# Self-attention, cross-attention and gated top-8 memory lookup over 32 batches

A Trainium2 kernel in raw Bass, and a series of changes to it. Each change is traced through the code, then its result is given.

The kernel runs four streams per batch: A (self-attention), X (cross-attention), F (routing and top-8 search) and G (gather and weighted sum), each one batch behind the stream before it. `pipeline` makes every engine walk the same `ORDER` list, with three trips unrolled at the start, a `Fori` in the middle and unrolled trips at the end. The Tensor engine fills PSUM banks as numbered jobs, and the Scalar and Vector engines drain them; `full` and `drained` semaphores, one pair per bank, order the refills by count. Inside the Vector engine `mark` and `settle` order dependent steps through one `steps` semaphore per stream. A closing loop reloads base and aggregate rows through a ring of four buffers laid over the weights, combines them with the gate and stores the output.

## The inputs

The reference program's inputs, by name, type and shape:

~~~text
x: float32 [32, 224, 512]
ctx_1024: float32 [32, 750, 512]
L0_attn_Wq: float32 [512, 512]
L0_attn_Wk: float32 [512, 512]
L0_attn_Wv: float32 [512, 512]
L0_attn_Wff: float32 [512, 512]
L0_attn_bff: float32 [512]
L0_xattn_Wk: float32 [512, 512]
L0_xattn_Wv: float32 [512, 512]
L0_xattn_bv: float32 [512]
L0_xattn_Wq: float32 [512, 512]
L0_xattn_bq: float32 [512]
L0_xattn_Wo: float32 [512, 512]
L0_xattn_bo: float32 [512]
L0_ffn_q_proj_w: float32 [128, 512]
L0_ffn_router_w: float32 [48, 128]
L0_ffn_aux_keys: float32 [2048, 128]
L0_ffn_aux_values: float32 [2048, 512]
L0_ffn_reliability_mask: float32 [2048]
L0_ffn_unc_w1: float32 [128, 512]
L0_ffn_unc_b1: float32 [128]
L0_ffn_unc_w2: float32 [1, 128]
L0_ffn_unc_b2: float32 [1]
L0_ffn_gate_w1: float32 []
L0_ffn_gate_bias: float32 []
~~~

## The kernel

This version passes the check below. Parts that the changes do not touch are left out, as marked.

~~~python
from contextlib import ExitStack
import concourse.bass as bass
from concourse import mybir
F32 = mybir.dt.float32
I32 = mybir.dt.int32
U32 = mybir.dt.uint32
ALU = mybir.AluOpType
ACT = mybir.ActivationFunctionType
AX_X = mybir.AxisListType.X
AX_XY = mybir.AxisListType.XY
P = 128
B, S, D = 32, 224, 512
C = D // P
T, R = 2, S // 2
H = 16
DH = D // H
HB = P // DH
NB = H // HB
UNITS = NB * T
SK = 750
KC = 6
KP = SK // KC
HK = SK // 2
N, K8, RD = 2048, 8, 48
BOT = 128
BANK = 512
EPS = 1e-5
RSQRT_SEED = 1597463007.0
A_BANKS, X_BANKS, F_BANKS = 4, 2, 2
A_JOBS, X_JOBS, F_JOBS = 52, 24, 12
A_XT, A_QK, A_V, A_OT, A_FF = 0, 2, 6, 48, 50
def a_scores(u):
    return 8 + 2 * u if u < 2 else 14 + 5 * (u - 2)
def a_probs(u):
    return (12, 16, 21, 26, 31, 36, 41, 44)[u]
def a_mixed(u):
    return (18, 23, 28, 33, 38, 43, 46, 47)[u]
X_C0, X_XT, X_C1, X_G, X_S, X_P, X_U, X_M = 0, 4, 6, 10, 12, 16, 20, 22
F_XT, F_R, F_L, F_S = 0, 2, 3, 4
ORDER = (
    ("X", "norm", 0), ("F", "norm", 0), ("X", "ctx", 0), ("A", "norm", 0), ("X", "turn", 0),
    ("X", "ctx", 1), ("F", "turn", 0), ("X", "query", 0), ("G", "sum", 0), ("A", "turn", 0),
    ("F", "route", 0), ("A", "qk", 0), ("X", "score", 0), ("A", "value", 0), ("X", "score", 1),
    ("A", "score", 0), ("X", "prob", 0), ("A", "unit", 0), ("X", "prob", 1), ("A", "unit", 1),
    ("X", "mix", 0), ("A", "unit", 2), ("F", "learn", 0), ("A", "unit", 3), ("F", "score", 0),
    ("X", "out", 0), ("A", "unit", 4), ("F", "top", 0), ("A", "unit", 5), ("G", "sum", 1),
    ("A", "unit", 6), ("F", "score", 1), ("A", "unit", 7), ("A", "unit", 8), ("F", "top", 1),
    ("A", "turn_out", 0), ("A", "out", 0),
)
A_STEPS, X_STEPS, F_STEPS, G_STEPS = 21, 15, 18, 18
def build(nc, x, ctx, attn_wq, attn_wk, attn_wv, attn_wff, attn_bff, x_wk, x_wv, x_bv, x_wq, x_bq,
          x_wo, x_bo, q_proj_w, router_w, aux_keys, aux_values, mask, unc_w1, unc_b1, unc_w2,
          unc_b2, gate_w1, gate_bias, out):
    stack = ExitStack()
    with stack:
        def sb(name, shape, dt=F32):
            return stack.enter_context(nc.sbuf_tensor(name, shape, dt))
        def sem(name):
            return stack.enter_context(nc.semaphore(name))
        base_dram = nc.dram_tensor("base_scratch", [B, S, D], F32).ap()
        agg_dram = nc.dram_tensor("agg_scratch", [B, S, D], F32).ap()
        wqT, wkT, wvT, wffT, m1, m2 = (
            sb(n, [P, C, D]) for n in ("wqT", "wkT", "wvT", "wffT", "m1", "m2"))
        rkT = sb("rkT", [RD + 1, N])
        routeT = sb("routeT", [P, C, RD])
        unc1T = sb("unc1T", [P, C, BOT])
        rwT = sb("rwT", [P, RD])
# ... lines 68 to 103 left out
        sc = sb("sc", [P, N])
        top = sb("top", [R, T, K8])
        ntop = sb("ntop", [R, T])
        idx = sb("idx", [R, T, K8], U32)
# ... lines 108 to 123 left out
        psA = stack.enter_context(nc.psum_tensor("psA", [P, A_BANKS, BANK], F32))
        psX = stack.enter_context(nc.psum_tensor("psX", [P, X_BANKS, BANK], F32))
        psF = stack.enter_context(nc.psum_tensor("psF", [P, F_BANKS, BANK], F32))
# ... lines 127 to 131 left out
        setup_loaded = [sem(f"setup_loaded{k}") for k in range(4)]
        setup_full, setup_drained = sem("setup_full"), sem("setup_drained")
        const_step, const_ready = sem("const_step"), sem("const_ready")
        small_step = sem("small_step")
        waited = sem("waited")
        x_loaded, ctx_loaded = sem("x_loaded"), sem("ctx_loaded")
        xa_normed, xa_biased = sem("xa_normed"), sem("xa_biased")
        x1_normed, x1_biased = sem("x1_normed"), sem("x1_biased")
        x2_normed, base_ready, base_stored = sem("x2_normed"), sem("base_ready"), sem("base_stored")
        a_maxed, x_maxed = sem("a_maxed"), sem("x_maxed")
        sc_searched, top_ready, top_exped = sem("sc_searched"), sem("top_ready"), sem("top_exped")
        gathered, agg_ready, agg_stored = sem("gathered"), sem("agg_ready"), sem("agg_stored")
        steps = {s: sem(f"dve_step_{s}") for s in "AXFG"}
        log_done, mean_full = sem("log_done"), sem("mean_full")
        tail_step, gate_ready = sem("tail_step"), sem("gate_ready")
        logit_done, clip_ready = sem("logit_done"), sem("clip_ready")
        def wait(eng, s, value):
            if not (isinstance(value, int) and value <= 0):
                eng.wait_ge(s, value)
        def apart(eng):
            eng.sem_inc(waited, 1)
        def bank(s, j):
            return ps[s][:, j % banks[s], :]
        def nth(s, j, b):
            return jobs[s] // banks[s] * b + j // banks[s]
        def wait_free(eng, s, j, b):
            wait(eng, drained[s][j % banks[s]], nth(s, j, b))
        def wait_full(eng, s, j, b):
            wait(eng, full[s][j % banks[s]], nth(s, j, b) + 1)
        def wait_drained(eng, s, j, b):
            wait(eng, drained[s][j % banks[s]], nth(s, j, b) + 1)
        def pipeline(eng, step):
            def iteration(i):
                batch = {"A": i, "X": i - 1, "F": i - 2, "G": i - 3}
                for s, name, arg in ORDER:
                    b = batch[s]
                    outside = isinstance(b, int) and not 0 <= b < B
                    if (s, name) in step and not outside:
                        step[s, name](b, arg)
            for i in range(3):
                iteration(i)
            with eng.Fori(3, B - 1) as i:
                iteration(i)
            for i in range(B - 1, B + 3):
                iteration(i)
        def row(t, b):
            return t[b, :, :] if isinstance(b, int) else t[bass.ds(b, 1), :, :].rearrange("a s d -> (a s) d")
        def tiles(a):
            return a.rearrange("(t r) d -> r t d", r=R)
        def columns(a, b):
            return a[:, T * b:T * b + T] if isinstance(b, int) else a[:, bass.ds(T * b, T)]
# ... lines 183 to 189 left out
        SMALL = 10
        bv_rows = uT[:, :, 0:R]
        ring = [(w[0:R, 0:T, :], w[0:R, T:2 * T, :]) for w in (wqT, wkT, wvT, wffT)]
        RING = len(ring)
        tail_loaded = [sem(f"tail_loaded{k}") for k in range(RING)]
        tail_added = [sem(f"tail_added{k}") for k in range(RING)]
        tail_stored = [sem(f"tail_stored{k}") for k in range(RING)]
        block = stack.enter_context(nc.Block())
        @block.sync
        def _(sp):
            def rows(w):
                return w.rearrange("(c p) d -> p c d", p=P)
            def small(dst, src):
                sp.dma_start(dst, src).then_inc(setup_loaded[3], 16)
            for k, w in enumerate((attn_wq, attn_wk, attn_wv, attn_wff)):
                sp.dma_start(st[k], rows(w)).then_inc(setup_loaded[0], 16)
            with nc.allow_non_contiguous_dma(reason="bias columns, once"):
                small(bvc[:, :], x_bv.rearrange("(c p) -> p c", p=P))
                small(bqc[:, :], x_bq.rearrange("(c p) -> p c", p=P))
                small(b1c[:, :], unc_b1.rearrange("(p a) -> p a", a=1))
                small(w2c[:, :], unc_w2.rearrange("a p -> p a"))
            small(bff[:, :], attn_bff.partition_broadcast(R))
            small(cb[:, :], x_bo.partition_broadcast(R))
            small(b2c[:, :], unc_b2.partition_broadcast(R))
            small(gwc[:, :], gate_w1.partition_broadcast(R))
            small(gbc[:, :], gate_bias.partition_broadcast(R))
            small(rkT[RD:RD + 1, :], mask.rearrange("(a n) -> a n", a=1))
            sp.dma_start(xa[:, :, :], tiles(row(x, 0))).then_inc(x_loaded, 16)
            sp.wait_ge(setup_drained, ROUND1)
            for k, w in enumerate((x_wo, x_wv, x_wq, x_wk)):
                sp.dma_start(st[k], rows(w)).then_inc(setup_loaded[1], 16)
            sp.wait_ge(setup_drained, ROUND2)
            sp.dma_start(keys, aux_keys.rearrange("(c p) d -> p c d", p=P)).then_inc(setup_loaded[2], 16)
            sp.dma_start(qw, q_proj_w).then_inc(setup_loaded[2], 16)
            sp.dma_start(uw1, unc_w1).then_inc(setup_loaded[2], 16)
            sp.dma_start(rw, router_w).then_inc(setup_loaded[2], 16)
            sp.wait_ge(setup_drained, ROUND3)
            sp.dma_start(cxv, row(ctx, 0).rearrange("(p j) d -> p j d", j=KC)).then_inc(ctx_loaded, 16)
            def next_ctx(b, _):
                if isinstance(b, int) and b == B - 1:
                    return
                wait_full(sp, "X", X_U + 1, b)
                sp.dma_start(cxv, row(ctx, b + 1).rearrange("(p j) d -> p j d", j=KC)).then_inc(ctx_loaded, 16)
            def next_x(b, _):
                if isinstance(b, int) and b == B - 1:
                    return
                wait_drained(sp, "A", A_FF + 1, b)
                sp.dma_start(xa[:, :, :], tiles(row(x, b + 1))).then_inc(x_loaded, 16)
            def store_base(b, _):
                sp.wait_ge(base_ready, b + 1)
                sp.dma_start(tiles(row(base_dram, b)), x2[:, :, :]).then_inc(base_stored, 16)
            def store_agg(b, t):
                sp.wait_ge(agg_ready, T * b + t + 1)
                sp.dma_start(tiles(row(agg_dram, b))[:, t, :], agg[:, :]).then_inc(agg_stored, 16)
            pipeline(sp, {("X", "mix"): next_ctx, ("A", "out"): next_x, ("F", "norm"): store_base,
                          ("G", "sum"): store_agg})
            sp.wait_ge(base_stored, 16 * B)
            sp.wait_ge(agg_stored, 16 * T * B)
            with sp.Fori(0, B // RING) as q:
                for k, (base_t, agg_t) in enumerate(ring):
                    sp.wait_ge(tail_stored[k], 16 * q)
                    sp.dma_start(base_t, tiles(row(base_dram, RING * q + k))).then_inc(tail_loaded[k], 16)
                    sp.dma_start(agg_t, tiles(row(agg_dram, RING * q + k))).then_inc(tail_loaded[k], 16)
        @block.gpsimd
        def _(pool):
            nc.gpsimd.memset(ident[:, :], 0.0).then_inc(const_step, 1)
            nc.gpsimd.memset(qmask[:, :], float(D) ** -0.5).then_inc(const_step, 1)
            nc.gpsimd.memset(ones[:, :], 1.0)
            nc.gpsimd.memset(va[:, :, :, :], 1.0)
            nc.gpsimd.memset(rqT[:, :], 1.0)
            pool.wait_ge(const_step, 2)
            nc.gpsimd.affine_select(out=ident[:, :], in_=ident[:, :], compare_op=ALU.not_equal, fill=1.0,
                                    base=0, pattern=[[-1, P]], channel_multiplier=1)
            nc.gpsimd.affine_select(out=qmask[:, :], in_=qmask[:, :], compare_op=ALU.is_ge, fill=0.0,
                                    base=0, pattern=[[-DH, HB]], channel_multiplier=1).then_inc(const_step, 1)
            pool.wait_ge(const_step, 3)
            nc.gpsimd.affine_select(out=qmask[:, :], in_=qmask[:, :], compare_op=ALU.is_ge, fill=0.0,
                                    base=DH - 1, pattern=[[DH, HB]], channel_multiplier=-1).then_inc(const_ready, 1)
            def bias_x(b, _):
                pool.wait_ge(xa_normed, b + 1)
                nc.gpsimd.tensor_tensor(xa[:, :, :], xa[:, :, :], bff[:, :].unsqueeze(1).to_broadcast([R, T, D]),
                                        ALU.add).then_inc(xa_biased, 1)
            def bias_x1(b, _):
                pool.wait_ge(x1_normed, b + 1)
                nc.gpsimd.tensor_tensor(x1[:, :, :], x1[:, :, :], cb[:, :].unsqueeze(1).to_broadcast([R, T, D]),
                                        ALU.add).then_inc(x1_biased, 1)
            def add_base(b, _):
                pool.wait_ge(x2_normed, b + 1)
                nc.gpsimd.tensor_tensor(x2[:, :, :], x2[:, :, :], xnf[:, :, :], ALU.add).then_inc(base_ready, 1)
            def gather(b, t):
                pool.wait_ge(sc_searched, T * b + t + 1)
                wait(pool, agg_ready, T * b + t)
                apart(pool)
                for k in range(K8):
                    pool.indirect_dma_start(vgv[:, k, :], None, aux_values,
                                            bass.IndirectOffsetOnAxis(ap=idx[:, t, k:k + 1], axis=0)).then_inc(gathered, 16)
            pool.wait_ge(setup_loaded[3], 16 * SMALL)
            pool.wait_ge(setup_drained, ROUND3)
            pipeline(pool, {("A", "norm"): bias_x, ("X", "norm"): bias_x1, ("F", "norm"): add_base,
                            ("G", "sum"): lambda b, t: gather(b, 1) if t == 0 else None,
                            ("F", "top"): lambda b, t: gather(b, 0) if t == 0 else None})
        @block.scalar
        def _(act):
            def copy_out(s, j, b, dst, src):
                wait_full(act, s, j, b)
                nc.scalar.copy(dst, src).then_inc(drained[s][j % banks[s]], 1)
            def turn(s, first, dst):
                def step(b, _):
                    for j in range(2):
                        copy_out(s, first + j, b, dst[:, 2 * j:2 * j + 2, :],
                                 bank(s, first + j)[:, 0:2 * S].rearrange("p (c s) -> p c s", c=2))
                return step
            def value(b, _):
                for t in range(T):
                    copy_out("A", A_V + t, b, va[:, t, :, 0:DH],
                             bank("A", A_V + t)[0:R, :].rearrange("p (h d) -> p h d", h=H))
            def exp_scores(b, u):
                if u >= 2:
                    wait_full(act, "A", a_probs(u - 2) + 1, b)
                for j in range(2):
                    job = a_scores(u) + j
                    act.wait_ge(a_maxed, 2 * UNITS * b + 2 * u + j + 1)
                    for h in (2 * j, 2 * j + 1):
                        last = nc.scalar.activation(pa[:, u % 2, h, :], bank("A", job)[0:R, (h % 2) * S:(h % 2 + 1) * S],
                                                    ACT.Exp, bias=nmax[:, u % 2, h:h + 1])
                    last.then_inc(drained["A"][job % A_BANKS], 1)
            def unit(b, u):
                if u + 1 < UNITS:
                    exp_scores(b, u + 1)
            def ctx_turned(b, part):
                for q in (4 * part, 4 * part + 2):
                    j = (X_C0 if part == 0 else X_C1) + q % 4
                    copy_out("X", j, b, cxTv[:, q // 2, 0:HK], bank("X", j)[:, 0:HK])
            def query(b, _):
                for j in range(2):
                    wait_full(act, "X", X_G + j, b)
                    for k in range(2):
                        c = 2 * j + k
                        last = nc.scalar.activation(gT[:, c, :], bank("X", X_G + j)[:, k * S:(k + 1) * S],
                                                    ACT.Identity, bias=gb[:, c:c + 1])
                    last.then_inc(drained["X"][(X_G + j) % X_BANKS], 1)
            def x_exp(b, t):
                act.wait_ge(x_maxed, T * b + t + 1)
                for j in range(2):
                    job = X_S + 2 * t + j
                    nc.scalar.activation(px[:, t, j * HK:(j + 1) * HK], bank("X", job)[0:R, 0:HK], ACT.Exp,
                                         bias=xmax[:, t:t + 1], accum_out=xsum[:, t, j:j + 1])\
                        .then_inc(drained["X"][job % X_BANKS], 1)
            def route(b, _):
                wait_full(act, "F", F_R, b)
                nc.scalar.copy(rqT[0:RD, :], bank("F", F_R)[0:RD, 0:S])
                nc.scalar.activation(h1[:, :], bank("F", F_R)[:, S:2 * S], ACT.Gelu, bias=b1c[:, 0:1])\
                    .then_inc(drained["F"][F_R % F_BANKS], 1)
            def f_score(b, t):
                wait(act, sc_searched, T * b + t)
                for n in range(4):
                    j = F_S + 4 * t + n
                    copy_out("F", j, b, sc[0:R, n * BANK:(n + 1) * BANK], bank("F", j)[0:R, :])
            def f_top(b, t):
                act.wait_ge(top_ready, T * b + t + 1)
                wait(act, agg_ready, T * (b - 1) + t + 1)
                nc.scalar.activation(wt[:, t, :], top[:, t, :], ACT.Exp, bias=ntop[:, t:t + 1],
                                     accum_out=wsum[:, t:t + 1]).then_inc(top_exped, 1)
            act.wait_ge(setup_loaded[3], 16 * SMALL)
            act.wait_ge(setup_drained, ROUND3)
            act.wait_ge(const_ready, 1)
            pipeline(act, {("A", "turn"): turn("A", A_XT, xnaT), ("A", "turn_out"): turn("A", A_OT, xnaT),
                           ("X", "turn"): turn("X", X_XT, xnxT), ("X", "mix"): turn("X", X_U, uT),
                           ("F", "turn"): turn("F", F_XT, xnfT), ("A", "value"): value,
                           ("A", "score"): exp_scores, ("A", "unit"): unit, ("X", "ctx"): ctx_turned,
                           ("X", "query"): query, ("X", "score"): x_exp, ("F", "route"): route,
                           ("F", "score"): f_score, ("F", "top"): f_top})
            act.wait_ge(steps["F"], F_STEPS * B)
            nc.scalar.activation(var_all[:, :], var_all[:, :], ACT.Ln, bias=1.0, accum_out=lsum[:, :])\
# ... lines 364 to 367 left out
            nc.scalar.activation(gate[:, :], gate[:, :], ACT.Sigmoid, scale=gwc[:, 0:1], bias=gbc[:, 0:1])\
                .then_inc(gate_ready, 1)
            with act.Fori(0, B // RING) as q:
                for k, (base_t, _) in enumerate(ring):
                    act.wait_ge(tail_added[k], q + 1)
                    act.dma_start(tiles(row(out, RING * q + k)), base_t).then_inc(tail_stored[k], 16)
            for k in range(RING):
                act.wait_ge(tail_stored[k], 16 * (B // RING))
        @block.vector
        def _(dve):
            count = {}
            def mark(s, ins):
                ins.then_inc(steps[s], 1)
                count[s] += 1
            def settle(s, b):
                dve.wait_ge(steps[s], per_batch[s] * b + count[s])
            per_batch = {"A": A_STEPS, "X": X_STEPS, "F": F_STEPS, "G": G_STEPS}
            def norm(s, b, src, dst, normed):
                count[s] = 0
                for t in range(T):
                    last = nc.vector.bn_stats(stats[s][:, t, :], src[:, t, :])
                mark(s, last)
                settle(s, b)
                apart(dve)
                for t in range(T):
                    last = nc.vector.bn_aggr(mv[s][:, t, :], stats[s][:, t, :])
                mark(s, last)
                settle(s, b)
                mark(s, nc.vector.tensor_scalar(ve[s][:, :], mv[s][:, :, 1], EPS, None, ALU.add))
                settle(s, b)
                mark(s, nc.vector.tensor_scalar(rstd[s][:, :].bitcast(I32), ve[s][:, :].bitcast(I32), -0.5, RSQRT_SEED,
                                                ALU.mult, ALU.add))
                for _ in range(3):
                    settle(s, b)
                    mark(s, nc.vector.scalar_tensor_tensor(tmp[s][:, :], rstd[s][:, :], -0.5, ve[s][:, :], ALU.mult, ALU.mult))
                    settle(s, b)
                    mark(s, nc.vector.tensor_tensor(tmp[s][:, :], tmp[s][:, :], rstd[s][:, :], ALU.mult))
                    settle(s, b)
                    mark(s, nc.vector.scalar_tensor_tensor(rstd[s][:, :], tmp[s][:, :], 1.5, rstd[s][:, :], ALU.add, ALU.mult))
                settle(s, b)
                for t in range(T):
                    last = nc.vector.tensor_scalar(dst[:, t, :], src[:, t, :], mv[s][:, t, 0:1], rstd[s][:, t:t + 1],
                                                   ALU.subtract, ALU.mult)
                last.then_inc(normed, 1)
            def a_norm(b, _):
                dve.wait_ge(x_loaded, 16 * (b + 1))
                wait_full(dve, "A", A_XT + 1, b - 1)
                norm("A", b, xa, xna, xa_normed)
            def x_norm(b, _):
                wait_drained(dve, "A", A_FF, b)
                wait_drained(dve, "A", A_FF + 1, b)
                wait_full(dve, "X", X_XT + 1, b - 1)
                norm("X", b, x1, xnx, x1_normed)
            def f_norm(b, _):
                wait_drained(dve, "X", X_M, b)
                wait_drained(dve, "X", X_M + 1, b)
                wait_full(dve, "F", F_XT + 1, b - 1)
                wait(dve, base_ready, b)
                norm("F", b, x2, xnf, x2_normed)
                dve.wait_ge(x2_normed, b + 1)
                for t in range(T):
                    last = nc.vector.bn_stats(stats["F"][:, t, :], xnf[:, t, :])
                mark("F", last)
                settle("F", b)
                apart(dve)
                for t in range(T):
                    last = nc.vector.bn_aggr(mv["F"][:, t, :], stats["F"][:, t, :])
                mark("F", last)
                settle("F", b)
                mark("F", nc.vector.tensor_copy(columns(var_all, b), mv["F"][:, :, 1]))
            def qk(b, _):
                for k in range(NB):
                    j = A_QK + k
                    wait_full(dve, "A", j, b)
                    nc.vector.tensor_tensor(qm[:, k, :, :], bank("A", j)[:, 0:S].unsqueeze(1).to_broadcast([P, HB, S]),
                                            qmask[:, :].unsqueeze(2).to_broadcast([P, HB, S]), ALU.mult)
                    nc.vector.tensor_copy(kT[:, k, :], bank("A", j)[:, S:2 * S]).then_inc(drained["A"][j % A_BANKS], 1)
            def maxima(b, u):
                for j in range(2):
                    job = a_scores(u) + j
                    wait_full(dve, "A", job, b)
                    nc.vector.tensor_reduce(nmax[:, u % 2, 2 * j:2 * j + 2],
                                            bank("A", job)[0:R, 0:2 * S].rearrange("p (h s) -> p h s", h=2),
                                            AX_X, ALU.max, negate=True).then_inc(a_maxed, 1)
            def probs_turned(b, u):
                for t in range(T):
                    j = a_probs(u) + t
                    wait_full(dve, "A", j, b)
                    nc.vector.tensor_copy(paT[:, u % 2, t, :, :], bank("A", j)[0:R, 0:HB * R].rearrange("p (h q) -> p h q", h=HB))\
                        .then_inc(drained["A"][j % A_BANKS], 1)
            def mixed(b, u):
                k, t = divmod(u, T)
                j = a_mixed(u)
                wait_full(dve, "A", j, b)
                src = bank("A", j)[0:R, 0:HB * (DH + 1)].rearrange("p (h d) -> p h d", h=HB)
                mark("A", nc.vector.reciprocal(rsum[:, u, :], src[:, :, DH]))
                settle("A", b)
                nc.vector.tensor_tensor(oa[:, t, HB * k:HB * (k + 1), :], src[:, :, 0:DH],
                                        rsum[:, u, :].unsqueeze(2).to_broadcast([R, HB, DH]), ALU.mult)\
                    .then_inc(drained["A"][j % A_BANKS], 1)
            def unit(b, u):
                if u + 1 < UNITS:
                    maxima(b, u + 1)
                if u < UNITS:
                    probs_turned(b, u)
                if u >= 1:
                    mixed(b, u - 1)
            def a_out(b, _):
                assert count["A"] == A_STEPS
                dve.wait_ge(xa_biased, b + 1)
                for t in range(T):
                    j = A_FF + t
                    wait_full(dve, "A", j, b)
                    nc.vector.tensor_tensor(x1[:, t, :], bank("A", j)[0:R, :], xa[:, t, :], ALU.add)\
                        .then_inc(drained["A"][j % A_BANKS], 1)
            def ctx_turned(b, part):
                for q in (4 * part + 1, 4 * part + 3):
                    j = (X_C0 if part == 0 else X_C1) + q % 4
                    wait_full(dve, "X", j, b)
                    nc.vector.tensor_copy(cxTv[:, q // 2, HK:SK], bank("X", j)[:, 0:HK]).then_inc(drained["X"][j % X_BANKS], 1)
            def x_maxima(b, t):
                for j in range(2):
                    wait_full(dve, "X", X_S + 2 * t + j, b)
                nc.vector.tensor_reduce(xmax[:, t:t + 1], psX[0:R, :, 0:HK], AX_XY, ALU.max, negate=True).then_inc(x_maxed, 1)
            def x_probs_turned(b, t):
                for j in range(2):
                    job = X_P + 2 * t + j
                    wait_full(dve, "X", job, b)
                    nc.vector.tensor_copy(pxT[:, 3 * j:3 * j + 3, t * R:(t + 1) * R],
                                          bank("X", job)[0:KP, 0:3 * R].rearrange("p (j q) -> p j q", j=3))\
                        .then_inc(drained["X"][job % X_BANKS], 1)
            def x_out(b, _):
                mark("X", nc.vector.tensor_tensor(xrec[:, :], xsum[:, :, 0], xsum[:, :, 1], ALU.add))
                settle("X", b)
                mark("X", nc.vector.reciprocal(xrec[:, :], xrec[:, :]))
                settle("X", b)
                assert count["X"] == X_STEPS
                dve.wait_ge(x1_biased, b + 1)
                wait(dve, base_stored, 16 * b)
                for t in range(T):
                    j = X_M + t
                    wait_full(dve, "X", j, b)
                    nc.vector.scalar_tensor_tensor(x2[:, t, :], bank("X", j)[0:R, :], xrec[:, t:t + 1], x1[:, t, :],
                                                   ALU.mult, ALU.add).then_inc(drained["X"][j % X_BANKS], 1)
            def learn(b, _):
                wait_full(dve, "F", F_L, b)
                nc.vector.tensor_copy(columns(gate, b), bank("F", F_L)[0:R, 0:T]).then_inc(drained["F"][F_L % F_BANKS], 1)
            def f_top(b, t):
                for n in range(4):
                    wait_drained(dve, "F", F_S + 4 * t + n, b)
                apart(dve)
                mark("F", nc.vector.max(top[:, t, :], sc[0:R, :]))
                settle("F", b)
                nc.vector.tensor_scalar(ntop[:, t:t + 1], top[:, t, 0:1], -1.0, None, ALU.mult).then_inc(top_ready, 1)
                nc.vector.max_index(idx[:, t, :], top[:, t, :], sc[0:R, :]).then_inc(sc_searched, 1)
                assert t == 0 or count["F"] == F_STEPS
            def g_sum(b, t):
                if t == 0:
                    count["G"] = 0
                dve.wait_ge(top_exped, T * b + t + 1)
                mark("G", nc.vector.reciprocal(wsum[:, t:t + 1], wsum[:, t:t + 1]))
                settle("G", b)
                mark("G", nc.vector.tensor_scalar(wt[:, t, :], wt[:, t, :], wsum[:, t:t + 1], None, ALU.mult))
                settle("G", b)
                dve.wait_ge(gathered, 16 * K8 * (T * b + t + 1))
                wait(dve, agg_stored, 16 * (T * b + t))
                mark("G", nc.vector.tensor_scalar(agg[:, :], vgv[:, 0, :], wt[:, t, 0:1], None, ALU.mult))
                for k in range(1, K8):
                    settle("G", b)
                    last = nc.vector.scalar_tensor_tensor(agg[:, :], vgv[:, k, :], wt[:, t, k:k + 1], agg[:, :], ALU.mult, ALU.add)
                    if k < K8 - 1:
# ... lines 539 to 542 left out
            def made():
                dve.wait_ge(setup_full, fills[0] + 1)
                fills[0] += 1
                return psA[:, (fills[0] - 1) % A_BANKS, :]
# ... lines 547 to 565 left out
            assert fills[0] == ROUND3
            dve.wait_ge(const_ready, 1)
            pipeline(dve, {("A", "norm"): a_norm, ("X", "norm"): x_norm, ("F", "norm"): f_norm, ("A", "qk"): qk,
                           ("A", "score"): maxima, ("A", "unit"): unit, ("A", "out"): a_out, ("X", "ctx"): ctx_turned,
                           ("X", "score"): x_maxima, ("X", "prob"): x_probs_turned, ("X", "out"): x_out,
                           ("F", "learn"): learn, ("F", "top"): f_top, ("G", "sum"): g_sum})
            dve.wait_ge(mean_full, 1)
            nc.vector.tensor_scalar(rmean[:, :], bank("F", 0)[0:R, 0:1], 1.0 / (B * S), 1e-6, ALU.mult, ALU.add).then_inc(tail_step, 1)
# ... lines 574 to 582 left out
            dve.wait_ge(gate_ready, 1)
            with dve.Fori(0, B // RING) as q:
                for k, (base_t, agg_t) in enumerate(ring):
                    dve.wait_ge(tail_loaded[k], 32 * q + 32)
                    for t in range(T):
                        col = gate[:, bass.ds(T * RING * q + T * k + t, 1)]
                        last = nc.vector.scalar_tensor_tensor(base_t[:, t, :], agg_t[:, t, :], col, base_t[:, t, :],
                                                              ALU.mult, ALU.add)
                    last.then_inc(tail_added[k], 1)
        @block.tensor
        def _(pe):
            def product(dst, pairs):
                for n, (stationary, moving) in enumerate(pairs):
                    last = nc.tensor.matmul(dst, stationary, moving, start=n == 0, stop=n == len(pairs) - 1)
                return last
            def turned(dst, src):
                k = src.shape[0]
                return nc.tensor.transpose(dst, src, ident[0:k, 0:k])
            def filled(s, j, last):
                last.then_inc(full[s][j % banks[s]], 1)
            def turn(s, first, src):
                def step(b, _):
                    for j in range(2):
                        wait_free(pe, s, first + j, b)
                        for k in range(2):
                            for t in range(T):
                                at = k * S + t * R
                                last = turned(bank(s, first + j)[:, at:at + R],
                                              src[:, t, (2 * j + k) * P:(2 * j + k + 1) * P])
                        filled(s, first + j, last)
                return step
            def after(s, what, step):
                def waited(b, arg):
                    pe.wait_ge(what, b + 1)
                    step(b, arg)
                return waited
            def qk(b, _):
                wait_drained(pe, "A", A_XT + 1, b)
                for k in range(NB):
                    j = A_QK + k
                    wait_free(pe, "A", j, b)
                    for n, w in enumerate((wqT, wkT)):
                        last = product(bank("A", j)[:, n * S:(n + 1) * S],
                                       [(w[:, c, k * P:(k + 1) * P], xnaT[:, c, :]) for c in range(C)])
                    filled("A", j, last)
            def value(b, _):
                for t in range(T):
                    j = A_V + t
                    wait_free(pe, "A", j, b)
                    filled("A", j, product(bank("A", j)[0:R, :],
                                           [(xnaT[:, c, t * R:(t + 1) * R], wvT[:, c, :]) for c in range(C)]))
# ... lines 634 to 644 left out
            def probs(b, u):
                wait_drained(pe, "A", a_scores(u) + 1, b)
                for t in range(T):
                    j = a_probs(u) + t
                    wait_free(pe, "A", j, b)
                    for h in range(HB):
                        last = turned(bank("A", j)[0:R, h * R:(h + 1) * R], pa[:, u % 2, h, t * R:(t + 1) * R])
                    filled("A", j, last)
            def mixed(b, u):
# ... lines 654 to 661 left out
                filled("A", j, last)
            def unit(b, u):
                if u + 1 < UNITS:
                    scores(b, u + 1)
                if u < UNITS:
                    probs(b, u)
                if u >= 1:
                    mixed(b, u - 1)
            def turn_out(b, _):
                wait_drained(pe, "A", a_mixed(UNITS - 1), b)
                turn("A", A_OT, oa[:, :, :, :].rearrange("p t h d -> p t (h d)"))(b, _)
            def rows_times(s, first, what, src, w):
                def step(b, _):
                    wait_drained(pe, s, what, b)
                    for t in range(T):
                        wait_free(pe, s, first + t, b)
                        filled(s, first + t, product(bank(s, first + t)[0:R, :],
                                                     [(src[:, c, t * R:(t + 1) * R], w[:, c, :]) for c in range(C)]))
                return step
            def ctx_turn(b, part):
                if part == 0:
                    pe.wait_ge(ctx_loaded, 16 * (b + 1))
                for q in range(4 * part, 4 * part + 4):
                    j = (X_C0 if part == 0 else X_C1) + q % 4
                    wait_free(pe, "X", j, b)
                    for k in range(3):
                        last = turned(bank("X", j)[:, k * KP:(k + 1) * KP],
                                      cxv[:, 3 * (q % 2) + k, (q // 2) * P:(q // 2 + 1) * P])
                    filled("X", j, last)
            def query(b, _):
                wait_drained(pe, "X", X_XT + 1, b)
                for j in range(2):
                    wait_free(pe, "X", X_G + j, b)
                    for k in range(2):
                        i = 2 * j + k
                        last = product(bank("X", X_G + j)[:, k * S:(k + 1) * S],
                                       [(m1[:, c, i * P:(i + 1) * P], xnxT[:, c, :]) for c in range(C)])
                    filled("X", X_G + j, last)
            def x_scores(b, t):
                if t == 0:
                    for j in range(2):
                        wait_drained(pe, "X", X_G + j, b)
                for j in range(2):
                    job = X_S + 2 * t + j
                    wait_free(pe, "X", job, b)
                    filled("X", job, product(bank("X", job)[0:R, 0:HK],
                                             [(gT[:, c, t * R:(t + 1) * R], cxTv[:, c, j * HK:(j + 1) * HK]) for c in range(C)]))
            def x_probs(b, t):
                wait_drained(pe, "X", X_S + 2 * t, b)
                wait_drained(pe, "X", X_S + 2 * t + 1, b)
                for j in range(2):
                    job = X_P + 2 * t + j
                    wait_free(pe, "X", job, b)
                    for k in range(3):
                        n = 3 * j + k
                        last = turned(bank("X", job)[0:KP, k * R:(k + 1) * R], px[:, t, n * KP:(n + 1) * KP])
                    filled("X", job, last)
            def x_mix(b, _):
                for j in range(2):
                    wait_drained(pe, "X", X_P + 2 + j, b)
                for j in range(2):
                    wait_free(pe, "X", X_U + j, b)
# ... lines 724 to 728 left out
            def route(b, _):
                wait_drained(pe, "F", F_XT + 1, b)
                wait_free(pe, "F", F_R, b)
                product(bank("F", F_R)[0:RD, 0:S], [(routeT[:, c, :], xnfT[:, c, :]) for c in range(C)])
                filled("F", F_R, product(bank("F", F_R)[:, S:2 * S], [(unc1T[:, c, :], xnfT[:, c, :]) for c in range(C)]))
            def learn(b, _):
                wait_drained(pe, "F", F_R, b)
                wait_free(pe, "F", F_L, b)
                for t in range(T):
                    last = product(bank("F", F_L)[0:R, t:t + 1], [(h1[:, t * R:(t + 1) * R], w2c[:, :])])
                filled("F", F_L, last)
            def f_scores(b, t):
                for n in range(4):
                    j = F_S + 4 * t + n
                    wait_free(pe, "F", j, b)
                    filled("F", j, product(bank("F", j)[0:R, :],
                                           [(rqT[:, t * R:(t + 1) * R], rkT[:, n * BANK:(n + 1) * BANK])]))
            fills = [0]
            def place():
                wait(pe, setup_drained, fills[0] - A_BANKS + 1)
                fills[0] += 1
                return psA[:, (fills[0] - 1) % A_BANKS, :]
            def turn_weight(w):
                for i in range(C):
                    dst = place()
                    for o in range(C):
                        last = turned(dst[:, o * P:(o + 1) * P], w[:, o, i * P:(i + 1) * P])
                    last.then_inc(setup_full, 1)
            pe.wait_ge(const_ready, 1)
            pe.wait_ge(setup_loaded[0], 16 * 4)
            for k in range(4):
# ... lines 760 to 793 left out
            pipeline(pe, {("A", "turn"): after("A", xa_normed, turn("A", A_XT, xna)),
                          ("X", "turn"): after("X", x1_normed, turn("X", X_XT, xnx)),
                          ("F", "turn"): after("F", x2_normed, turn("F", F_XT, xnf)),
                          ("A", "qk"): qk, ("A", "value"): value, ("A", "score"): scores, ("A", "unit"): unit,
                          ("A", "turn_out"): turn_out, ("A", "out"): rows_times("A", A_FF, A_OT + 1, xnaT, wffT),
                          ("X", "ctx"): ctx_turn, ("X", "query"): query, ("X", "score"): x_scores,
                          ("X", "prob"): x_probs, ("X", "mix"): x_mix,
                          ("X", "out"): rows_times("X", X_M, X_U + 1, uT, m2),
                          ("F", "route"): route, ("F", "learn"): learn, ("F", "score"): f_scores})
            pe.wait_ge(log_done, 1)
            wait_free(pe, "F", 0, B)
            product(bank("F", 0)[0:R, 0:1], [(ones[0:R, 0:R], lsum[:, :])]).then_inc(mean_full, 1)
_INS = ['x', 'ctx_1024', 'L0_attn_Wq', 'L0_attn_Wk', 'L0_attn_Wv', 'L0_attn_Wff', 'L0_attn_bff', 'L0_xattn_Wk',
# ... lines 807 to 809 left out
def kernel(**inputs):
    import numpy as np
    import concourse.bacc as bacc
    from concourse.bass_utils import run_bass_kernel_spmd
    nc = bacc.Bacc("TRN2", target_bir_lowering=False, num_devices=1)
    arrays, args = {}, []
    for name in _INS:
# ... lines 817 to 820 left out
        args.append(nc.dram_tensor(f"in_{name}", a.shape, mybir.dt.from_np(a.dtype), kind="ExternalInput").ap())
    out = nc.dram_tensor("out", [B, S, D], F32, kind="ExternalOutput").ap()
# ... lines 823 to 825 left out
~~~

## The check

Each version is built for the chip and then run in the instruction-level simulator with its race detector on. The run must end, and the outputs must be finite and agree with the reference within bounds. A version can fail by a data race (a PSUM bank conflict among them), a semaphore race, a deadlock, NaN or inf, wrong values, a read of memory that it has not written, or a refusal by the build. The simulator fills memory that was never written with NaN and refuses most reads of bytes that still belong to an earlier tile.

## Change 1, to the kernel above

~~~diff
--- before.py
+++ after.py
@@ -279,7 +279,6 @@
             def gather(b, t):
                 pool.wait_ge(sc_searched, T * b + t + 1)
                 wait(pool, agg_ready, T * b + t)
-                apart(pool)
                 for k in range(K8):
                     pool.indirect_dma_start(vgv[:, k, :], None, aux_values,
                                             bass.IndirectOffsetOnAxis(ap=idx[:, t, k:k + 1], axis=0)).then_inc(gathered, 16)
@@ -388,7 +387,6 @@
                     last = nc.vector.bn_stats(stats[s][:, t, :], src[:, t, :])
                 mark(s, last)
                 settle(s, b)
-                apart(dve)
                 for t in range(T):
                     last = nc.vector.bn_aggr(mv[s][:, t, :], stats[s][:, t, :])
                 mark(s, last)
@@ -699,8 +697,9 @@
                     filled("X", X_G + j, last)
             def x_scores(b, t):
                 if t == 0:
-                    for j in range(2):
-                        wait_drained(pe, "X", X_G + j, b)
+                    wait_drained(pe, "X", X_G + 1, b)
+                    for j in range(2, 4):
+                        wait_drained(pe, "X", X_C1 + j, b)
                 for j in range(2):
                     job = X_S + 2 * t + j
                     wait_free(pe, "X", job, b)
~~~

The `apart` call is removed from `gather` and from `norm`, and `x_scores` replaces its wait for job `X_G` with waits for jobs `X_C1 + 2` and `X_C1 + 3`. Two things are to be checked: whether both halves of `gT` are written before `x_scores` reads them, and whether the waits alone hold the first indirect DMA in `gather` and `bn_aggr` in `norm`.

`query` on the Scalar engine serves jobs `X_G` and `X_G + 1`, numbers 10 and 11. Each writes two of the four slices of `gT`, and its second activation raises the drained count of bank 0 or bank 1. X has 24 jobs on 2 banks, so `nth` is 12b + j // 2. The kept wait for job 11 asks bank 1 for 12b + 6. The new waits, jobs 8 and 9, ask only for 12b + 5. Before the first product, `wait_free(pe, "X", job, b)` for job 12 asks bank 0 for 12b + 6, and only job 10's drain brings it there. Both halves of `gT` are written before the read.

In `gather`, the waits on `sc_searched` and `agg_ready` stand directly before the indirect DMAs, and `max_index` raises `sc_searched` when `idx` is written. In `norm`, `settle(s, b)` waits for the mark on the last `bn_stats` before `bn_aggr`. The removed call only added 1 to `waited`, on which no printed line waits, so every condition on these reads remains.

Verdict: it passes the check.

Result: the version passed the check.

## Change 2, to the kernel above

~~~diff
--- before.py
+++ after.py
@@ -149,7 +149,7 @@
             if not (isinstance(value, int) and value <= 0):
                 eng.wait_ge(s, value)
         def apart(eng):
-            eng.sem_inc(waited, 1)
+            eng.wait_ge(const_ready, 1)
         def bank(s, j):
             return ps[s][:, j % banks[s], :]
         def nth(s, j, b):
@@ -245,11 +245,14 @@
                           ("G", "sum"): store_agg})
             sp.wait_ge(base_stored, 16 * B)
             sp.wait_ge(agg_stored, 16 * T * B)
-            with sp.Fori(0, B // RING) as q:
+            def reload(q):
                 for k, (base_t, agg_t) in enumerate(ring):
-                    sp.wait_ge(tail_stored[k], 16 * q)
+                    wait(sp, tail_stored[k], 16 * q)
                     sp.dma_start(base_t, tiles(row(base_dram, RING * q + k))).then_inc(tail_loaded[k], 16)
                     sp.dma_start(agg_t, tiles(row(agg_dram, RING * q + k))).then_inc(tail_loaded[k], 16)
+            reload(0)
+            with sp.Fori(1, B // RING) as q:
+                reload(q)
         @block.gpsimd
         def _(pool):
             nc.gpsimd.memset(ident[:, :], 0.0).then_inc(const_step, 1)
~~~

The `apart` helper now waits for `const_ready` instead of incrementing `waited`, and the first pass of the tail reload is taken out of its loop. Two things are to be checked: whether a wait on `const_ready` does between a wait and the next instruction what the increment did, and whether the peeled `reload(0)` and the loop from 1 keep `tail_stored` and `tail_loaded` in step.

`const_ready` is raised once, by the last `affine_select` of the Pool engine, and no printed line lowers it. The Vector engine passes `dve.wait_ge(const_ready, 1)` before its `pipeline`, and the Pool engine issues that `affine_select` before its own. The new wait can therefore always be met. The waits that carry data order, such as `settle(s, b)` and `pool.wait_ge(sc_searched, T * b + t + 1)`, still stand in front of it. No printed line waits on `waited`, so losing its increments releases and blocks nothing.

`reload(0)` passes the integer 0 to `wait`, which returns at once; the earlier loop asked `tail_stored[k]` for 0, which holds from the start. The loop then runs q from 1 to 7 and asks for 16q, the total of q stores of buffer k at 16 each. Each `reload` adds 32 to `tail_loaded[k]`, and the Vector engine waits for `32 * q + 32`. One peeled pass and seven trips make eight passes, equal to the eight trips of the Vector and Scalar loops, so the counts stay in step.

Verdict: it passes the check.

Result: the version passed the check.

## Change 3, on top of change 2

This one passes the check and is taken as given; a later change starts from it.

~~~diff
--- before.py
+++ after.py
@@ -149,7 +149,7 @@
             if not (isinstance(value, int) and value <= 0):
                 eng.wait_ge(s, value)
         def apart(eng):
-            eng.wait_ge(const_ready, 1)
+            eng.sem_inc(waited, 1)
         def bank(s, j):
             return ps[s][:, j % banks[s], :]
         def nth(s, j, b):
@@ -432,7 +432,6 @@
                     last = nc.vector.bn_stats(stats["F"][:, t, :], xnf[:, t, :])
                 mark("F", last)
                 settle("F", b)
-                apart(dve)
                 for t in range(T):
                     last = nc.vector.bn_aggr(mv["F"][:, t, :], stats["F"][:, t, :])
                 mark("F", last)
~~~

## Change 4, on top of change 3

~~~diff
--- before.py
+++ after.py
@@ -432,6 +432,7 @@
                     last = nc.vector.bn_stats(stats["F"][:, t, :], xnf[:, t, :])
                 mark("F", last)
                 settle("F", b)
+                apart(dve)
                 for t in range(T):
                     last = nc.vector.bn_aggr(mv["F"][:, t, :], stats["F"][:, t, :])
                 mark("F", last)
@@ -517,7 +518,6 @@
             def f_top(b, t):
                 for n in range(4):
                     wait_drained(dve, "F", F_S + 4 * t + n, b)
-                apart(dve)
                 mark("F", nc.vector.max(top[:, t, :], sc[0:R, :]))
                 settle("F", b)
                 nc.vector.tensor_scalar(ntop[:, t:t + 1], top[:, t, 0:1], -1.0, None, ALU.mult).then_inc(top_ready, 1)
@@ -701,8 +701,9 @@
                     filled("X", X_G + j, last)
             def x_scores(b, t):
                 if t == 0:
-                    for j in range(2):
-                        wait_drained(pe, "X", X_G + j, b)
+                    wait_drained(pe, "X", X_G + 1, b)
+                    for j in range(2, 4):
+                        wait_drained(pe, "X", X_C1 + j, b)
                 for j in range(2):
                     job = X_S + 2 * t + j
                     wait_free(pe, "X", job, b)
~~~

The `apart` call returns to `f_norm` and leaves `f_top`, and `x_scores` waits for jobs `X_C1 + 2` and `X_C1 + 3` instead of `X_G`. Two things are to be checked: whether the waits on the drained F banks alone hold `nc.vector.max` until `sc` is complete, and whether `x_scores` reads `gT` only after both `query` jobs are drained.

`f_score` copies four 512-column slices into `sc`, and each copy raises the drained count of its F bank. F has 12 jobs on 2 banks, so `nth` is 6b + j // 2. For t = 0, `f_top` waits on jobs 4 to 7, which ask both banks for 6b + 3 and then 6b + 4. For t = 1, jobs 8 to 11 ask for 6b + 5 and 6b + 6. A bank is refilled only after its previous drain, so these counts belong to the four copies. All four waits stand before `nc.vector.max`; the removed call only raised `waited`, on which no printed line waits. `max` sees 2048 finished columns.

`query` drains jobs 10 and 11, each after two activations into `gT`. In `x_scores` the wait on `X_G + 1` asks bank 1 for 12b + 6. Jobs 8 and 9 ask only for 12b + 5, but `wait_free(pe, "X", job, b)` for job 12 asks bank 0 for 12b + 6, job 10's drain. It precedes the first product, so both `query` jobs are drained before `gT` is read.

Verdict: it passes the check.

Result: the version passed the check.

## Change 5, on top of change 1

~~~diff
--- before.py
+++ after.py
@@ -42,9 +42,9 @@
     ("X", "ctx", 1), ("F", "turn", 0), ("X", "query", 0), ("G", "sum", 0), ("A", "turn", 0),
     ("F", "route", 0), ("A", "qk", 0), ("X", "score", 0), ("A", "value", 0), ("X", "score", 1),
     ("A", "score", 0), ("X", "prob", 0), ("A", "unit", 0), ("X", "prob", 1), ("A", "unit", 1),
-    ("X", "mix", 0), ("A", "unit", 2), ("F", "learn", 0), ("A", "unit", 3), ("F", "score", 0),
-    ("X", "out", 0), ("A", "unit", 4), ("F", "top", 0), ("A", "unit", 5), ("G", "sum", 1),
-    ("A", "unit", 6), ("F", "score", 1), ("A", "unit", 7), ("A", "unit", 8), ("F", "top", 1),
+    ("X", "mix", 0), ("A", "unit", 2), ("F", "learn", 0), ("A", "unit", 3), ("X", "out", 0),
+    ("G", "sum", 1), ("A", "unit", 4), ("F", "score", 0), ("A", "unit", 5), ("F", "score", 1),
+    ("A", "unit", 6), ("F", "top", 0), ("A", "unit", 7), ("A", "unit", 8), ("F", "top", 1),
     ("A", "turn_out", 0), ("A", "out", 0),
 )
 A_STEPS, X_STEPS, F_STEPS, G_STEPS = 21, 15, 18, 18
@@ -279,6 +279,7 @@
             def gather(b, t):
                 pool.wait_ge(sc_searched, T * b + t + 1)
                 wait(pool, agg_ready, T * b + t)
+                apart(pool)
                 for k in range(K8):
                     pool.indirect_dma_start(vgv[:, k, :], None, aux_values,
                                             bass.IndirectOffsetOnAxis(ap=idx[:, t, k:k + 1], axis=0)).then_inc(gathered, 16)
@@ -387,6 +388,7 @@
                     last = nc.vector.bn_stats(stats[s][:, t, :], src[:, t, :])
                 mark(s, last)
                 settle(s, b)
+                apart(dve)
                 for t in range(T):
                     last = nc.vector.bn_aggr(mv[s][:, t, :], stats[s][:, t, :])
                 mark(s, last)
~~~

The `apart` calls in `gather` and `norm` are put back, and `ORDER` moves both F scores ahead of F top 0, with X out and G sum 1 earlier. Two things are to be checked: whether every engine can reach what the others wait for when `f_score` awaits `sc_searched`, and whether `vgv`, `wt` and `agg` are each consumed before being overwritten in the new order.

In the new `ORDER`, `("F", "score", 1)` stands before `("A", "unit", 6)` and `("F", "top", 0)` after it. At trip i = 2, F is at batch 0 and A at batch 2. `f_score(0, 0)` drains jobs 4 to 7, which brings both F banks to 4. The Tensor engine fills jobs 8 and 9; job 10 then calls `wait_free` for bank 0 at 5, so job 8 must be drained.

Scalar drains job 8 only after `wait(act, sc_searched, T * b + t)`, here 1. `max_index` in Vector's `f_top(0, 0)` raises that, behind Vector's `unit(2, 6)`. This unit opens with `maxima(b, 7)`, which waits for job 39, bank 3, count 26 + 9 + 1 = 36. The Tensor engine serves it in its own `unit(2, 6)`, behind the blocked job 10. The Trainium skill, page "PSUM — Partial Sum Buffer", gives strict FIFO queues and matmuls in program order, so nothing steps past. The circle is closed.

The waits guarding `vgv`, `wt` and `agg` count by b and t, not by position. G is still at batch -1 here and runs nothing.

Verdict: it deadlocks.

Result: the version deadlocked.

~~~text
DeadlockException: Deadlock detected!
simulate(): machine quiescent with 35 timeline(s) still parked — deadlock:
  core 0 I-2024: parked on SemWait { wait: SyncWait { sync_type: semaphore, id: 103, ant_name: Some("A_full3"), wait_mode: sem_ge_imm, wait_value: Some(36), wait_reg: None }, receive_overhead_ns: 7 }
  core 0 I-2026: parked on DeviceAcquire { device: Engine { engine: DVE, component: WAIT_STAGE }, role: OTHER, parts: DeviceParts { mask: 65535, mode: 0 } }
  core 0 I-2028: parked on DeviceAcquire { device: Engine { engine: DVE, component: WAIT_STAGE }, role: OTHER, parts: DeviceParts { mask: 65535, mode: 0 } }
  core 0 I-2030: parked on DeviceAcquire { device: Engine { engine: DVE, component: WAIT_STAGE }, role: OTHER, parts: DeviceParts { mask: 65535, mode: 0 } }
[cut]
~~~
